# A change to a kernel

A Trainium2 kernel in raw Bass. Each change is traced through the code before it is run; then its result is given, and at the end why.

## The inputs

From the reference program:

~~~python
kernel_name = 'mk_conv_seq_d2_conv_nhwc384_r2_1a9451'
~~~

The reference program's inputs, by name, type and shape:

~~~text
x: float32 [8, 32, 32, 192]
L0_conv_w1: float32 [32, 17, 8, 24, 24, 2]
L0_conv_b1: float32 [32, 17, 8, 24, 2]
L0_conv_norm1_w: float32 [192]
L0_conv_norm1_b: float32 [192]
L0_conv_norm2_w: float32 [192]
L0_conv_norm2_b: float32 [192]
L0_conv_mlp_w1: float32 [192, 768]
L0_conv_mlp_b1: float32 [768]
L0_conv_mlp_w2: float32 [768, 192]
L0_conv_mlp_b2: float32 [192]
L1_conv_norm1_scale: float32 [192]
L1_conv_norm1_bias: float32 [192]
L1_conv_Wu: float32 [192, 192]
L1_conv_bu: float32 [192]
L1_conv_Wg: float32 [192, 192]
L1_conv_bg: float32 [192]
L1_conv_A: float32 [192, 192]
L1_conv_norm2_scale: float32 [192]
L1_conv_norm2_bias: float32 [192]
L1_conv_mlp_w1: float32 [192, 768]
L1_conv_mlp_b1: float32 [768]
L1_conv_mlp_w2: float32 [768, 192]
L1_conv_mlp_b2: float32 [192]
~~~

## The kernel

This version passes the check below. Parts that the changes do not touch are left out, as marked.

~~~python
import itertools
from contextlib import ExitStack
import numpy as np
import concourse.bass as bass
from concourse import mybir
F32 = mybir.dt.float32
F32R = mybir.dt.float32r
ALU = mybir.AluOpType
ACT = mybir.ActivationFunctionType
P = 128
B, H, W, C = 8, 32, 32, 192
WF = W // 2 + 1
NB, BS = 8, 24
HID = 4 * C
TOK = B * H * W
NT = TOK // P
TPB = NT // B
HH = P // W
HALF = C // 2
NH = NB // 2
NG = WF // 2
GT = 4
NGRP = NT // GT
GTOK = GT * P
MT = HID // P
C1 = C - P
STEPS = 8
EPS0, EPS1 = 1e-5, 1e-6
def dft_tables():
    h = np.arange(H)
    th = 2 * np.pi * np.outer(h, h) / H
    co, si = np.cos(th) / np.sqrt(H), np.sin(th) / np.sqrt(H)
    fw, iw = np.zeros((W, W)), np.zeros((W, W))
    for k in range(W // 2):
        fw[:, 2 * k] = co[:, k]
        iw[2 * k, :] = co[k] * (1 if k == 0 else 2)
        if k:
            fw[:, 2 * k + 1] = -si[:, k]
            iw[2 * k + 1, :] = -2 * si[k]
    fw[:, 1], iw[1, :] = co[:, W // 2], co[W // 2]
    eye = np.eye(HH)
    fwd_w, inv_w = np.kron(eye, fw), np.kron(eye, iw)
    fc = np.block([[co, -si], [si, co]])
    ic = np.block([[co, si], [-si, co]])
    z = np.zeros((2 * H, 2 * H))
    fwd_h = np.block([[fc, z], [z, fc]])
    inv_h = np.block([[ic, z], [z, ic]])
    fwd_h0 = np.zeros((P, 3 * 2 * H))
    fwd_h0[0:H, 0:2 * H] = fc[0:H]
    fwd_h0[2 * H:, 2 * H:4 * H] = fc
    fwd_h0[H:2 * H, 4 * H:] = fc[0:H]
    return [a.astype(np.float32) for a in (fwd_w, inv_w, fwd_h, fwd_h0, inv_h)]
def block_ones():
    s = np.zeros((NH, 2, NH, B, 2 * H))
    for n in range(NH):
        s[n, 0, n] = 1
    return s.reshape(NH, -1).astype(np.float32)
def passed(eng, sem, value):
    if not isinstance(value, int) or value > 0:
        eng.wait_ge(sem, value)
def words(tile_):
    return itertools.cycle([tile_[:, k:k + 1] for k in range(tile_.shape[1])])
def held(nc, dve, scratch, sem, value):
    passed(dve, sem, value)
    nc.vector.memset(next(scratch), 0.0)
def rolled(eng, count, body, head=1, tail=2):
    for i in range(head):
        body(i)
    with eng.Fori(head, count - tail) as i:
        body(i)
    for i in range(count - tail, count):
        body(i)
def build(nc, t, out):
    ctx = ExitStack()
    with ctx:
        X = ctx.enter_context(nc.sbuf_tensor("X", [P, NT, C], F32))
        mv = ctx.enter_context(nc.sbuf_tensor("mv", [P, NT, 2], F32))
        ident = ctx.enter_context(nc.sbuf_tensor("ident", [P, P], F32))
        F1 = nc.dram_tensor("rows_spectrum", [W, H, B, C], F32, kind="Internal").ap()
        F2 = nc.dram_tensor("rows_mixed", [B, H, W, C], F32, kind="Internal").ap()
        fourier(nc, t, X, F1, F2)
        with nc.sbuf_tensor("XS", [P, NT, C], F32) as XS:
            inverse_rows(nc, t, X, XS, mv, ident, F2)
            mlp(nc, t, "L0_conv_", "norm2_w", "norm2_b", ACT.Gelu, EPS0, XS, X, mv, ident, None)
        gated_scan(nc, t, X, mv, ident)
        mlp(nc, t, "L1_conv_", "norm2_scale", "norm2_bias", ACT.Gelu_apprx_tanh, EPS1, X, X, mv, ident, out)
def fourier(nc, t, X, F1, F2):
    with ExitStack() as ctx:
        def sb(name, shape, dt=F32):
            return ctx.enter_context(nc.sbuf_tensor(name, shape, dt))
        def sem(name):
            return ctx.enter_context(nc.semaphore(name))
        fwd_w = sb("fwd_w", [P, P])
        fwd_h = sb("fwd_h", [P, P])
        fwd_h0 = sb("fwd_h0", [P, 6 * H])
        inv_h = sb("inv_h", [P, P])
        gamma = sb("gamma", [HALF, 2])
        beta = sb("beta", [HALF, 2])
        dc = sb("dc", [HALF, 2])
        st = sb("st", [P, TPB, 6])
        mvb = sb("mvb", [P, TPB, 2])
        scratch = words(sb("scratch", [P, 16]))
        sd = sb("sd", [P, TPB])
        rs = sb("rs", [P, TPB])
        xn = [sb(f"xn{s}", [P, TPB, C]) for s in range(2)]
        d1 = [sb(f"d1{s}", [P, TPB, C]) for s in range(2)]
        d2 = sb("d2", [P, B, C])
        xh = [sb(f"xh{s}", [HALF, 2, B, 2 * H]) for s in range(2)]
        x16 = [sb(f"x16{s}", [HALF, 2, B, H]) for s in range(2)]
        S = [sb(f"S{s}", [HALF + NH, 2 * NH * B, 2 * H]) for s in range(2)]
        Wt = [sb(f"Wt{s}", [HALF + NH, 2, H, 2 * BS]) for s in range(2)]
        cross = [sb(f"cross{s}", [P, 8, BS]) for s in range(2)]
        Y = sb("Y", [P, H, BS])
        Yt = sb("Yt", [P, BS, H])
        Z = sb("Z", [P, B, 2, HALF])
        d3 = sb("d3", [P, B * C])
        ps = ctx.enter_context(nc.psum_tensor("psF", [P, 8, 512], F32))
        consts, zeroed, ones_in = sem("consts"), sem("zeroed"), sem("ones_in")
        x_in = [sem(f"x_in{s}") for s in range(2)]
        stats, aggr, eps_in, rooted, recip, normed = (sem(n) for n in ("stats", "aggr", "eps_in", "rooted", "recip", "normed"))
        rows_done, d1_done, dc_done = sem("rows_done"), sem("d1_done"), sem("dc_done")
        f1_out = [sem(f"f1_out{s}") for s in range(2)]
        d2_in, hdft, xh_done, k16_dft, k16_done = sem("d2_in"), sem("hdft"), sem("xh_done"), sem("k16_dft"), sem("k16_done")
        s_in = [sem(f"s_in{s}") for s in range(2)]
        w_in = [sem(f"w_in{s}") for s in range(2)]
        mixed, crossed, summed, turned, relu = sem("mixed"), sem("crossed"), sem("summed"), sem("turned"), sem("relu")
        inv_done, d3_done, f2_out = sem("inv_done"), sem("d3_done"), sem("f2_out")
        x_v = t["x"].rearrange("b (t hh) w c -> b (hh w) t c", hh=HH)
        f1_w = F1.rearrange("k (t hh) b c -> hh b k t c", hh=HH)
        f1_r = F1.rearrange("(g q) h b c -> g (q h) (b c)", q=4)
        f2_w = F2.rearrange("b h k c -> k h b c")
        w_v = t["L0_conv_w1"].rearrange("h k (s n) i o r -> s k (n i) h (o r)", s=2)
        b_v = t["L0_conv_b1"].rearrange("h k (s n) o r -> s k n h (o r)", s=2)
        N_CONST = 4 + 4
        UNITS = 2 * (NG + 1)
        block = ctx.enter_context(nc.Block())
        def load_weights(eng, g, s, bins=2):
            for k in range(bins):
                eng.dma_start(Wt[s][0:HALF, k], w_v[s, 2 * g + k]).then_inc(w_in[s], 16)
                eng.dma_start(Wt[s][HALF:HALF + NH, k], b_v[s, 2 * g + k]).then_inc(w_in[s], 16)
        def expand(eng, s, src, bins=2):
            for n in range(NH):
                rows = slice(n * BS, (n + 1) * BS)
                dst = S[s][rows].rearrange("p (r n b) f -> p r n b f", r=2, n=NH)[:, :, n, :, 0:bins * H]
                if bins == 2:
                    eng.dma_start(dst, src[rows]).then_inc(s_in[s], 16)
                else:
                    for r in range(2):
                        eng.dma_start(dst[:, r], src[rows, r]).then_inc(s_in[s], 16)
        @block.sync
        def _(sp):
            sp.dma_start(fwd_w[:, :], t["fwd_w"]).then_inc(consts, 16)
            sp.dma_start(fwd_h[:, :], t["fwd_h"]).then_inc(consts, 16)
            sp.dma_start(fwd_h0[:, :], t["fwd_h0"]).then_inc(consts, 16)
            sp.dma_start(inv_h[:, :], t["inv_h"]).then_inc(consts, 16)
            for s in range(2):
                sp.dma_start(gamma[:, s:s + 1], t["L0_conv_norm1_w"].rearrange("(s c o) -> s c o", s=2, o=1)[s]).then_inc(consts, 16)
                sp.dma_start(beta[:, s:s + 1], t["L0_conv_norm1_b"].rearrange("(s c o) -> s c o", s=2, o=1)[s]).then_inc(consts, 16)
            def image(i, s):
                b = 2 * i + s
                passed(sp, x_in[s], 16 * i)
                sp.dma_start(X[:, bass.ds(b * TPB, TPB), :], x_v[b]).then_inc(x_in[s], 16)
            def store_rows(i, s):
                b = 2 * i + s
                sp.wait_ge(d1_done, (b + 1) * 4)
                for hh in range(HH):
                    sp.dma_start(f1_w[hh, b], d1[s][hh * W:(hh + 1) * W]).then_inc(f1_out[s], 16)
            for s in range(2):
                image(0, s)
            with sp.Fori(1, B // 2) as i:
                for s in range(2):
                    image(i, s)
                    store_rows(i - 1, s)
            for s in range(2):
                store_rows(B // 2 - 1, s)
            for s in range(2):
                sp.wait_ge(f1_out[s], 16 * HH * B // 2)
            def spectrum_rows(g):
                sp.dma_start(d2[:, :, :], f1_r[g]).then_inc(d2_in, 16)
            def store_mixed(g):
                sp.wait_ge(d3_done, 4 * (g + 1))
                for q in range(4):
                    if not (isinstance(g, int) and g == 0 and q == 1):
                        sp.dma_start(f2_w[4 * g + q], d3[q * H:(q + 1) * H, :].rearrange("p (b c) -> p b c", b=B)).then_inc(f2_out, 16)
            spectrum_rows(0)
            sp.wait_ge(zeroed, 3)
            for s in range(2):
                sp.dma_start(S[s][HALF:HALF + NH].rearrange("p a f -> p (a f)"), t["block_ones"]).then_inc(ones_in, 16)
            for s in range(2):
                sp.wait_ge(xh_done, 4 * (s + 1))
                expand(sp, s, xh[s])
            sp.wait_ge(k16_dft, 2)
            spectrum_rows(1)
            def group(g, last=False):
                for s in range(2):
                    sp.wait_ge(mixed, 4 * (2 * g + s + 1))
                    if last:
                        load_weights(sp, g + 1, s, 1)
                        expand(sp, s, x16[s], 1)
                    else:
                        load_weights(sp, g + 1, s)
                        sp.wait_ge(xh_done, 4 * (2 * (g + 1) + s + 1))
                        expand(sp, s, xh[s])
                    if s == 0 and not (isinstance(g, int) and g == 0):
                        store_mixed(g - 1)
                if not last and not (isinstance(g, int) and g == NG - 2):
                    sp.wait_ge(hdft, 2 * 2 * (g + 2))
                    spectrum_rows(g + 2)
            group(0)
            group(1)
            with sp.Fori(2, NG - 2) as g:
                group(g)
            group(NG - 2)
            group(NG - 1, True)
            store_mixed(NG - 1)
            sp.wait_ge(d3_done, 4 * (NG + 1))
            sp.dma_start(f2_w[1], d3[0:H, :].rearrange("p (b c) -> p b c", b=B)).then_inc(f2_out, 16)
            sp.wait_ge(f2_out, 16 * 4 * NG)
        @block.gpsimd
        def _(pool):
            nc.gpsimd.memset(S[0][:, :, :], 0.0).then_inc(zeroed, 1)
        @block.scalar
        def _(act):
            for s in range(2):
                load_weights(act, 0, s)
            def root(b):
                act.wait_ge(eps_in, b + 1)
                nc.scalar.activation(sd[:, :], mvb[:, :, 1], ACT.Sqrt).then_inc(rooted, 1)
            def rows_out(i, s):
                b = 2 * i + s
                for q in range(4):
                    act.wait_ge(rows_done, 4 * b + q + 1)
                    if q == 0:
                        passed(act, f1_out[s], 16 * HH * i)
                    nc.scalar.activation(d1[s][:, 2 * q:2 * q + 2, :],
                                         ps[:, 4 * s + q, 0:2 * C].rearrange("p (t c) -> p t c", t=2),
                                         ACT.Copy).then_inc(d1_done, 1)
            def pair(i, last=False):
                root(2 * i + 1)
                rows_out(i, 0)
                if not last:
                    root(2 * i + 2)
                rows_out(i, 1)
            root(0)
            pair(0)
            with act.Fori(1, B // 2 - 1) as i:
                pair(i)
            pair(B // 2 - 1, True)
            def unit(u, bins=2):
                for j in range(4):
                    act.wait_ge(mixed, 4 * u + j + 1)
                    passed(act, summed, 4 * u + j - 1)
                    v = ps[:, j, 0:8 * 2 * BS].rearrange("p (h o r) -> p h o r", h=8, r=2)
                    for k in range(bins):
                        re, im = 2 * k * H, (2 * k + 1) * H
                        nc.scalar.activation(cross[j % 2][re:re + H], v[im:im + H, :, :, 1], ACT.Copy,
                                             scale=-1.0).then_inc(crossed, 1)
                        nc.scalar.activation(cross[j % 2][im:im + H], v[re:re + H, :, :, 1],
                                             ACT.Copy).then_inc(crossed, 1)
            unit(0)
            with act.Fori(1, 2 * NG) as u:
                unit(u)
            for u in range(2 * NG, UNITS):
                unit(u, 1)
        @block.vector
        def _(dve):
            nc.vector.memset(S[1][:, :, :], 0.0).then_inc(zeroed, 1)
            nc.vector.memset(Y[:, :, :], 0.0).then_inc(zeroed, 1)
            dve.wait_ge(consts, 16 * N_CONST)
            nc.vector.tensor_scalar(dc[:, :], beta[:, :], float(np.sqrt(H * W)), None, ALU.mult).then_inc(dc_done, 1)
            def measure(i, s):
                b = 2 * i + s
                dve.wait_ge(x_in[s], 16 * (i + 1))
                held(nc, dve, scratch, aggr, TPB * b)
                for k in range(TPB):
                    nc.vector.bn_stats(st[:, k, :], X[:, b * TPB + k, :]).then_inc(stats, 1)
                passed(dve, normed, TPB * b)
                held(nc, dve, scratch, stats, TPB * (b + 1))
                for k in range(TPB):
                    nc.vector.bn_aggr(mvb[:, k, :], st[:, k, :]).then_inc(aggr, 1)
                dve.wait_ge(aggr, TPB * (b + 1))
                nc.vector.tensor_scalar(mvb[:, :, 1], mvb[:, :, 1], EPS0, None, ALU.add).then_inc(eps_in, 1)
            def normalise(i, s):
                b = 2 * i + s
                dve.wait_ge(rooted, b + 1)
                nc.vector.reciprocal(rs[:, :], sd[:, :]).then_inc(recip, 1)
                dve.wait_ge(recip, b + 1)
                passed(dve, rows_done, 4 * (b - 1))
                for k in range(TPB):
                    nc.vector.tensor_scalar(xn[s][:, k, :], X[:, b * TPB + k, :], mvb[:, k, 0:1], rs[:, k:k + 1],
                                            ALU.subtract, ALU.mult).then_inc(normed, 1)
            def pair(i):
                for s in range(2):
                    measure(i, s)
                    normalise(i, s)
            pair(0)
            with dve.Fori(1, B // 2) as i:
                pair(i)
            def channels_out(u, s, g0=False):
                for q in range(2):
                    dve.wait_ge(hdft, 2 * u + q + 1)
                    if q == 0 and not g0:
                        dve.wait_ge(s_in[s], 16 * NH * (u // 2 if isinstance(u, int) else (u - s) // 2))
                    v = ps[0:HALF, 4 + q, :].rearrange("p (b k r h) -> p r b k h", b=4, k=2, r=2)
                    for r in range(2):
                        nc.vector.tensor_scalar(
                            xh[s][:, r, 4 * q:4 * q + 4, :].rearrange("p b (k h) -> p b k h", k=2),
                            v[:, r], gamma[:, s:s + 1], None, ALU.mult).then_inc(xh_done if not g0 else k16_done, 1)
            for s in range(2):
                channels_out(s, s, True)
                dve.wait_ge(k16_done, 7 * s + 4)
                dve.wait_ge(dc_done, 1)
                nc.vector.tensor_scalar(xh[s][:, 0, :, 0], xh[s][:, 0, :, 0], dc[:, s:s + 1], None,
                                        ALU.add).then_inc(xh_done, 4)
                dve.wait_ge(k16_dft, s + 1)
                v = ps[0:HALF, 6 + s, :].rearrange("p (b r h) -> p r b h", b=B, r=2)
                for r in range(2):
                    nc.vector.tensor_scalar(x16[s][:, r], v[:, r], gamma[:, s:s + 1], None,
                                            ALU.mult).then_inc(k16_done, 1)
                if s == 0:
                    nc.vector.tensor_scalar(dc[:, 0:1], dc[:, 0:1], 1.0, None, ALU.mult).then_inc(k16_done, 1)
            def unit(u, s, g, bins=2):
                for j in range(4):
                    dve.wait_ge(crossed, (16 * u + 4 * (j + 1)) if bins == 2 else
                                16 * 2 * NG + 8 * (u - 2 * NG) + 2 * (j + 1))
                    if j == 0:
                        passed(dve, turned, u)
                    v = ps[:, j, 0:8 * 2 * BS].rearrange("p (h o r) -> p h o r", h=8, r=2)
                    n = 2 * H * bins
                    nc.vector.tensor_tensor(Y[0:n, 8 * j:8 * j + 8, :], v[0:n, :, :, 0], cross[j % 2][0:n],
                                            ALU.add).then_inc(summed, 1)
                dve.wait_ge(summed, 4 * (u + 1))
                passed(dve, relu, u)
                nc.vector.transpose(Yt[:, :, :], Y[:, :, :].rearrange("p h o -> p o h")).then_inc(turned, 1)
                dve.wait_ge(turned, u + 1)
                passed(dve, inv_done, 4 * g)
                nc.vector.tensor_scalar(
                    Z[:, :, s, :].rearrange("p b (n o) -> p b n o", n=NH),
                    Yt[:, :, :].rearrange("p o (n b) -> p b n o", n=NH), 0.0, None, ALU.max).then_inc(relu, 1)
            def inverse_out(g):
                for j in range(4):
                    dve.wait_ge(inv_done, 4 * g + j + 1)
                    if j == 0:
                        passed(dve, f2_out, 16 * (4 * g - 1))
                    nc.vector.tensor_copy(d3[:, 384 * j:384 * j + 384], ps[:, 6 + j % 2, 0:384]).then_inc(d3_done, 1)
            def group(g):
                for s in range(2):
                    if not (isinstance(g, int) and g == NG - 1):
                        channels_out(2 * (g + 1) + s, s)
                    if s == 0 and not (isinstance(g, int) and g == 0):
                        inverse_out(g - 1)
                    unit(2 * g + s, s, g)
            group(0)
            group(1)
            with dve.Fori(2, NG - 1) as g:
                group(g)
            group(NG - 1)
            inverse_out(NG - 1)
            for s in range(2):
                unit(2 * NG + s, s, NG, 1)
            for j in range(4):
                dve.wait_ge(inv_done, 4 * NG + j + 1)
                if j == 0:
                    dve.wait_ge(f2_out, 16 * (4 * NG - 1))
                nc.vector.tensor_copy(d3[0:H, 384 * j:384 * j + 384], ps[0:H, 6 + j % 2, 0:384]).then_inc(d3_done, 1)
        @block.tensor
        def _(pe):
            pe.wait_ge(consts, 16 * N_CONST)
            def rows(i, s):
                b = 2 * i + s
                for q in range(4):
                    pe.wait_ge(normed, TPB * b + 2 * q + 2)
                    if q == 0:
                        passed(pe, d1_done, 4 * (b - 1))
                    pe.matmul(ps[:, 4 * s + q, 0:2 * C], fwd_w[:, :],
                              xn[s][:, 2 * q:2 * q + 2, :].rearrange("p t c -> p (t c)"),
                              start=True, stop=True).then_inc(rows_done, 1)
            for s in range(2):
                rows(0, s)
            with pe.Fori(1, B // 2) as i:
                for s in range(2):
                    rows(i, s)
            def columns(u, s, g):
                if s == 0:
                    pe.wait_ge(d2_in, 16 * (g + 1))
                for q in range(2):
                    if isinstance(g, int) and g == 0:
                        table = fwd_h0[:, 0:4 * H]
                        passed(pe, k16_done, 7 * s)
                    else:
                        table = fwd_h[:, :]
                        pe.wait_ge(xh_done, 4 * (u - 1) + 2 * q + 2)
                    for b in range(4):
                        mm = pe.matmul(ps[0:HALF, 4 + q, P * b:P * b + P],
                                       d2[:, 4 * q + b, HALF * s:HALF * s + HALF], table, start=True, stop=True)
                    mm.then_inc(hdft, 1)
            pe.wait_ge(d1_done, 4 * B)
            for s in range(2):
                columns(s, s, 0)
                for b in range(B):
                    mm = pe.matmul(ps[0:HALF, 6 + s, 2 * H * b:2 * H * b + 2 * H],
                                   d2[:, b, HALF * s:HALF * s + HALF], fwd_h0[:, 4 * H:], start=True, stop=True)
                mm.then_inc(k16_dft, 1)
            def products(u, s, g, bins=2):
                pe.wait_ge(s_in[s], 16 * NH * (g + 1) if bins == 2 else 16 * NH * (NG + 2))
                pe.wait_ge(w_in[s], 64 * (g + 1) if bins == 2 else 64 * NG + 32)
                if isinstance(g, int) and g == 0:
                    pe.wait_ge(ones_in, 32)
                for j in range(4):
                    passed(pe, summed, 4 * (u - 1) + j + 1)
                    for hl in range(8):
                        for k in range(bins):
                            h = 8 * j + hl
                            mm = pe.matmul(ps[2 * H * k:2 * H * k + 2 * H, j, 48 * hl:48 * hl + 48],
                                           S[s][:, :, k * H + h], Wt[s][:, k, h, :], start=True, stop=True)
                    mm.then_inc(mixed, 1)
            def inverse(g, rows=P, width=P):
                pe.wait_ge(relu, 2 * (g + 1))
                z = Z[0:rows].rearrange("p b s c -> p (b s c)")
                for j in range(4):
                    passed(pe, d3_done, 4 * g + j - 1)
                    pe.matmul(ps[0:width, 6 + j % 2, 0:384], inv_h[0:rows, 0:width], z[:, 384 * j:384 * j + 384],
                              start=True, stop=True).then_inc(inv_done, 1)
            def group(g):
                for s in range(2):
                    products(2 * g + s, s, g)
                    if not (isinstance(g, int) and g == NG - 1):
                        columns(2 * (g + 1) + s, s, g + 1)
                    if s == 0 and not (isinstance(g, int) and g == 0):
                        inverse(g - 1)
            pe.wait_ge(k16_done, 13)
            group(0)
            group(1)
            with pe.Fori(2, NG - 1) as g:
                group(g)
            group(NG - 1)
            inverse(NG - 1)
            for s in range(2):
                products(2 * NG + s, s, NG, 1)
            inverse(NG, 2 * H, H)
def inverse_rows(nc, t, X, XS, mv, ident, F2):
    with ExitStack() as ctx:
        def sb(name, shape, dt=F32):
            return ctx.enter_context(nc.sbuf_tensor(name, shape, dt))
        def sem(name):
            return ctx.enter_context(nc.semaphore(name))
        inv_w = sb("inv_w", [P, P])
        d4 = [sb(f"d4{s}", [P, TPB, C]) for s in range(2)]
        st = sb("st2", [P, TPB, 6])
        mvb = sb("mvb2", [P, TPB, 2])
        scratch = words(sb("scratch2", [P, 16]))
        filed = sem("i_filed")
        ps = ctx.enter_context(nc.psum_tensor("psI", [P, 8, 512], F32))
        consts = sem("i_consts")
        d4_in = [sem(f"d4_in{s}") for s in range(2)]
        rows_done, xs_done, stats, aggr, added = (sem(n) for n in ("i_rows", "i_xs", "i_stats", "i_aggr", "i_added"))
        f2_v = F2.rearrange("b (t hh) k c -> b (hh k) t c", hh=HH)
        block = ctx.enter_context(nc.Block())
        @block.sync
        def _(sp):
            sp.dma_start(inv_w[:, :], t["inv_w"]).then_inc(consts, 16)
            sp.dma_start(ident[:, :], t["ident"]).then_inc(consts, 16)
            def image(i, s):
                passed(sp, rows_done, 4 * (2 * i + s - 1))
                sp.dma_start(d4[s][:, :, :], f2_v[2 * i + s]).then_inc(d4_in[s], 16)
            for s in range(2):
                image(0, s)
            with sp.Fori(1, B // 2) as i:
                for s in range(2):
                    image(i, s)
            sp.wait_ge(consts, 32)
        @block.tensor
        def _(pe):
            pe.wait_ge(consts, 32)
            def image(i, s):
                pe.wait_ge(d4_in[s], 16 * (i + 1))
                passed(pe, xs_done, 4 * (2 * i + s - 1))
                for q in range(4):
                    pe.matmul(ps[:, 4 * s + q, 0:2 * C], inv_w[:, :],
                              d4[s][:, 2 * q:2 * q + 2, :].rearrange("p t c -> p (t c)"),
                              start=True, stop=True).then_inc(rows_done, 1)
            for s in range(2):
                image(0, s)
            with pe.Fori(1, B // 2) as i:
                for s in range(2):
                    image(i, s)
        @block.scalar
        def _(act):
            with act.Fori(0, B // 2) as i:
                for s in range(2):
                    b = 2 * i + s
                    for q in range(4):
                        act.wait_ge(rows_done, 4 * b + q + 1)
                        nc.scalar.activation(XS[:, bass.ds(b * TPB + 2 * q, 2), :],
                                             ps[:, 4 * s + q, 0:2 * C].rearrange("p (t c) -> p t c", t=2),
                                             ACT.Copy).then_inc(xs_done, 1)
        @block.vector
        def _(dve):
            dve.wait_ge(consts, 32)
            def image(b):
                passed(dve, aggr, TPB * b)
                for k in range(TPB):
                    if k % 2 == 0:
                        held(nc, dve, scratch, xs_done, 4 * b + k // 2 + 1)
                    nc.vector.bn_stats(st[:, k, :], XS[:, b * TPB + k, :]).then_inc(stats, 1)
                passed(dve, filed, b)
                held(nc, dve, scratch, stats, TPB * (b + 1))
                for k in range(TPB):
                    nc.vector.bn_aggr(mvb[:, k, :], st[:, k, :]).then_inc(aggr, 1)
                dve.wait_ge(aggr, TPB * (b + 1))
                nc.vector.tensor_scalar(mv[:, bass.ds(b * TPB, TPB), :], mvb[:, :, :], 1.0, None,
                                        ALU.mult).then_inc(filed, 1)
            image(0)
            with dve.Fori(1, B) as b:
                image(b)
        @block.gpsimd
        def _(pool):
            with pool.Fori(0, B) as b:
                pool.wait_ge(xs_done, 4 * (b + 1))
                nc.gpsimd.tensor_tensor(X[:, bass.ds(b * TPB, TPB), :], X[:, bass.ds(b * TPB, TPB), :],
                                        XS[:, bass.ds(b * TPB, TPB), :], ALU.add).then_inc(added, 1)
def split_weights(nc, act, dve_side, raw_hi_lo, loaded, count, hi_done, lo_done):
    eng, side = act, dve_side
    for n, (raw, hi, lo) in enumerate(raw_hi_lo):
        if side == "hi":
            if n == 0:
                eng.wait_ge(loaded, count)
            nc.scalar.activation(hi, raw, ACT.Copy).then_inc(hi_done, 1)
        else:
            eng.wait_ge(hi_done, n + 1)
            nc.vector.tensor_tensor(lo, raw, hi.bitcast(F32), ALU.subtract).then_inc(lo_done, 1)
def mlp(nc, t, pre, wname, bname, gelu, eps, SRC, X, mv, ident, out):
    with ExitStack() as ctx:
        def sb(name, shape, dt=F32):
            return ctx.enter_context(nc.sbuf_tensor(pre + name, shape, dt))
        def sem(name):
            return ctx.enter_context(nc.semaphore(pre + name))
# ... lines 538 to 554 left out
        scratch = words(sb("scratch", [P, 16]))
        filed = sem("filed")
        ps = ctx.enter_context(nc.psum_tensor(pre + "ps", [P, 8, 512], F32))
        TB, RB, AB = 0, 2, 4
        (loaded, w_hi, w_lo, eps_in, rooted, recip, normed, tposed, y_done, t_hi, t_lo, fc1, act1, h_hi, h_lo, fc2,
         parted, x_done, stats, aggr, biased) = (sem(n) for n in (
             "loaded", "w_hi", "w_lo", "eps_in", "rooted", "recip", "normed", "tposed", "y_done", "t_hi", "t_lo",
             "fc1", "act1", "h_hi", "h_lo", "fc2", "parted", "x_done", "stats", "aggr", "biased"))
        stored = sem("stored")
        N = NGRP
        col = lambda v, a, b: t[v][a:b].rearrange("(c o) -> c o", o=1)
# ... lines 566 to 580 left out
        def _(sp):
            with nc.allow_non_contiguous_dma(reason="bias columns"):
                for dst, src in loads:
                    sp.dma_start(dst, src).then_inc(loaded, 16)
            if out is not None:
                o_v = out.rearrange("b (t hh) w c -> (hh w) (b t) c", hh=HH)
                def store(i):
                    sp.wait_ge(x_done, GT * (i + 1))
                    sp.dma_start(o_v[:, bass.ds(GT * i, GT), :], X[:, bass.ds(GT * i, GT), :]).then_inc(stored, 16)
                with sp.Fori(0, N) as i:
                    store(i)
                sp.wait_ge(stored, 16 * N)
            sp.wait_ge(loaded, 16 * len(loads))
        @block.gpsimd
        def _(pool):
            pool.wait_ge(loaded, 16 * len(loads))
            with pool.Fori(0, N) as i:
                pool.wait_ge(normed, GT * (i + 1))
                for k in range(GT):
                    nc.gpsimd.tensor_tensor(X[:, GT * i + k, :], X[:, GT * i + k, :], b2[:, :],
                                            ALU.add).then_inc(biased, 1)
        @block.scalar
        def _(act):
            act.wait_ge(eps_in, 1)
            nc.scalar.activation(sd[:, :], sd[:, :], ACT.Sqrt).then_inc(rooted, 1)
            split_weights(nc, act, "hi", splits, loaded, 16 * len(loads), w_hi, w_lo)
            def channels(i):
                for k in range(2):
                    act.wait_ge(tposed, 2 * i + k + 1)
                    passed(act, t_lo, 2 * (i - 1) + k + 1)
                    nc.scalar.activation(y[:, k, :], ps[:, TB + k, :], ACT.Identity, bias=bet[:, k:k + 1],
                                         scale=gam[:, k:k + 1]).then_inc(y_done, 1)
                for k, dst in enumerate((thi, tst)):
                    act.wait_ge(y_done, 2 * i + k + 1)
                    passed(act, fc1, MT * i)
                    nc.scalar.activation(dst[:, :], y[:, k, :], ACT.Copy).then_inc(t_hi, 1)
            def hidden(i, m):
                n = MT * i + m
                act.wait_ge(fc1, n + 1)
                passed(act, h_lo, n - 2)
                nc.scalar.activation(hf[:, m % 3, :], ps[:, RB + m % 2, :], gelu,
                                     bias=b1[:, m:m + 1]).then_inc(act1, 1)
            def high(i, m):
                n = MT * i + m
                act.wait_ge(act1, n + 1)
                if m == 0:
                    passed(act, fc2, GT * i)
                nc.scalar.activation(hhi[:, m, :], hf[:, m % 3, :], ACT.Copy).then_inc(h_hi, 1)
            def group(i):
                channels(i)
                for m in range(MT):
                    hidden(i, m)
                    if m:
                        high(i, m - 1)
                high(i, MT - 1)
            rolled(act, N, group, 1, 0)
        @block.vector
        def _(dve):
            nc.vector.tensor_scalar(sd[:, :], mv[:, :, 1], eps, None, ALU.add).then_inc(eps_in, 1)
            dve.wait_ge(rooted, 1)
            nc.vector.reciprocal(rs[:, :], sd[:, :]).then_inc(recip, 1)
            dve.wait_ge(recip, 1)
            def normalise(i):
                passed(dve, tposed, 2 * i)
                for k in range(GT):
                    n = GT * i + k
                    for to, fr in ((slice(0, C), slice(0, C)), (slice(C, 2 * P), slice(P, C))):
                        ins = nc.vector.tensor_scalar(xn[:, k, to], SRC[:, n, fr], mv[:, n, 0:1],
                                                      rs[:, bass.ds(n, 1)], ALU.subtract, ALU.mult)
                    ins.then_inc(normed, 1)
            normalise(0)
            split_weights(nc, dve, "lo", splits, loaded, 16 * len(loads), w_hi, w_lo)
            def low_channels(i):
                dve.wait_ge(t_hi, 2 * i + 1)
                nc.vector.tensor_tensor(tlo[:, :], y[:, 0, :], thi[:, :].bitcast(F32), ALU.subtract).then_inc(t_lo, 1)
                dve.wait_ge(t_hi, 2 * i + 2)
                nc.vector.tensor_tensor(tst[C1:P, :], y[C1:P, 1, :], tst[C1:P, :].bitcast(F32),
                                        ALU.subtract).then_inc(t_lo, 1)
            def low_hidden(i, m):
                dve.wait_ge(h_hi, MT * i + m + 1)
                nc.vector.tensor_tensor(hlo[:, m, :], hf[:, m % 3, :], hhi[:, m, :].bitcast(F32),
                                        ALU.subtract).then_inc(h_lo, 1)
            def output(i, k):
                n = GT * i + k
                dve.wait_ge(fc2, n + 1)
                dve.wait_ge(biased, n + 1)
                passed(dve, x_done, n - 1)
                nc.vector.tensor_tensor(part[:, k % 2, :], ps[:, AB + k, 0:C], X[:, n, :], ALU.add).then_inc(parted, 1)
                dve.wait_ge(parted, n + 1)
                nc.vector.tensor_tensor(X[:, n, :], ps[:, AB + k, C:2 * C], part[:, k % 2, :],
                                        ALU.add).then_inc(x_done, 1)
            def measure(i, k):
                if out is None:
                    n = GT * i + k
                    if k == 0:
                        passed(dve, aggr, GT * i)
                    held(nc, dve, scratch, x_done, n + 1)
                    nc.vector.bn_stats(st[:, k, :], X[:, n, :]).then_inc(stats, 1)
            def collect(i):
                if out is None:
                    passed(dve, filed, i)
                    held(nc, dve, scratch, stats, GT * (i + 1))
                    for k in range(GT):
                        nc.vector.bn_aggr(mvb[:, k, :], st[:, k, :]).then_inc(aggr, 1)
                    dve.wait_ge(aggr, GT * (i + 1))
                    nc.vector.tensor_scalar(mv[:, bass.ds(GT * i, GT), :], mvb[:, :, :], 1.0, None,
                                            ALU.mult).then_inc(filed, 1)
            def group(i):
                head = isinstance(i, int) and i == 0
                low_channels(i)
                if not (isinstance(i, int) and i == N - 1):
                    normalise(i + 1)
                for m in range(MT):
                    if not head and m < GT:
                        output(i - 1, m)
                    if not head and 1 <= m <= GT:
                        measure(i - 1, m - 1)
                    low_hidden(i, m)
                if not head:
                    collect(i - 1)
# ... lines 701 to 707 left out
        def _(pe):
            pe.wait_ge(w_hi, len(splits))
            def turn(i):
                for k in range(2):
                    passed(pe, y_done, 2 * (i - 1) + k + 1)
                    for j in range(GT):
                        if k == 0:
                            pe.wait_ge(normed, GT * i + j + 1)
                            src = xn[:, j, 0:P]
                        else:
                            src = xn[:, j, P:2 * P]
                        mm = pe.transpose(ps[:, TB + k, P * j:P * j + P], src, ident[:, :])
                    mm.then_inc(tposed, 1)
            def first(i):
                for m in range(MT):
                    n = MT * i + m
                    cut = slice(P * m, P * m + P)
                    passed(pe, act1, n - 1)
                    terms = [(w1h[:, 0, cut], thi), (w1l[:, 0, cut], thi), (w1h[:, 1, cut], tst),
                             (w1l[:, 1, cut], tst), (w1h[:, 0, cut], tlo)]
                    if m == 0:
                        pe.wait_ge(t_hi, 2 * i + 1)
                    for q, (w, x) in enumerate(terms):
                        if m == 0 and q == 2:
                            pe.wait_ge(t_lo, 2 * i + 2)
                        mm = pe.matmul(ps[:, RB + m % 2, :], w, x[:, :], start=(q == 0), stop=(q == 4))
                    mm.then_inc(fc1, 1)
            def second(i):
                passed(pe, x_done, GT * i)
                for m in range(MT):
                    pe.wait_ge(h_lo, MT * i + m + 1)
                    for k in range(GT):
                        cut = slice(P * k, P * k + P)
                        full = (hhi[:, m, cut], w2hl[:, m].rearrange("p a c -> p (a c)"), ps[:, AB + k, 0:2 * C])
                        low = (hlo[:, m, cut], w2hl[:, m, 0, :], ps[:, AB + k, C:2 * C])
                        for n, (x, w, o) in enumerate((full, low) if m == 0 else (low, full)):
                            mm = pe.matmul(o, x, w, start=(m == 0 and n == 0), stop=(m == MT - 1 and n == 1),
                                           skip_group_check=True)
                        if m == MT - 1:
                            mm.then_inc(fc2, 1)
            turn(0)
            pe.wait_ge(w_lo, len(splits))
            first(0)
            def group(i):
                turn(i + 1)
                second(i)
                first(i + 1)
            rolled(pe, N - 1, group, 1, 0)
            second(N - 1)
def gated_scan(nc, t, X, mv, ident):
    pre = "L1_conv_"
    with ExitStack() as ctx:
        def sb(name, shape, dt=F32):
            return ctx.enter_context(nc.sbuf_tensor("sc_" + name, shape, dt))
        def sem(name):
            return ctx.enter_context(nc.semaphore("sc_" + name))
        NSET = NT // (2 * GT)
        raw = sb("raw", [P, 3, 6, P])
        wh, wl = sb("wh", [P, 3, 6, P], F32R), sb("wl", [P, 3, 6, P], F32R)
        U, G, A = 0, 1, 2
# ... lines 768 to 779 left out
        scratch = words(sb("scratch", [P, 16]))
        filed = sem("filed")
        ps = ctx.enter_context(nc.psum_tensor("sc_ps", [P, 8, 512], F32))
        loaded, zeroed, w_hi, w_lo, eps_in, rooted, recip, stats, aggr, turned_back = (sem(n) for n in (
            "loaded", "zeroed", "w_hi", "w_lo", "eps_in", "rooted", "recip", "stats", "aggr", "turned_back"))
        x_done = sem("x_done")
        names = ("normed", "tposed", "y_done", "y_hi", "y_lo", "mm", "u_out", "g_out", "fixed", "mult", "h_done",
                 "h_hi", "h_lo")
        Q = [{n: sem(f"{n}{c}") for n in names} for c in range(2)]
# ... lines 789 to 801 left out
        MM = 3 * (2 + STEPS - 1)
        HL = 3 * (STEPS - 1)
        block = ctx.enter_context(nc.Block())
        @block.sync
        def _(sp):
            sp.wait_ge(zeroed, 1)
            for dst, src in loads:
                sp.dma_start(dst, src).then_inc(loaded, 16)
            sp.wait_ge(loaded, 16 * len(loads))
        @block.gpsimd
        def _(pool):
            nc.gpsimd.memset(raw[:, :, :, :], 0.0).then_inc(zeroed, 1)
        def tile_of(j):
            return 0 if j < 2 else 1
        @block.scalar
        def _(act):
            act.wait_ge(eps_in, 1)
            nc.scalar.activation(sd[:, :], sd[:, :], ACT.Sqrt).then_inc(rooted, 1)
            split_weights(nc, act, "hi", splits, loaded, 16 * len(loads), w_hi, w_lo)
            def channels(i, c):
                q = Q[c]
                for j in range(3):
                    act.wait_ge(q["tposed"], 3 * i + j + 1)
                    k = tile_of(j)
                    nc.scalar.activation(hid[c][:, j, :], ps[:, 3 * c + j, :], ACT.Identity, bias=bet[:, k:k + 1],
                                         scale=gam[:, k:k + 1]).then_inc(q["y_done"], 1)
                for j in range(3):
                    act.wait_ge(q["y_done"], 3 * i + j + 1)
                    nc.scalar.activation(hi[c][:, j, :], hid[c][:, j, :], ACT.Copy).then_inc(q["y_hi"], 1)
            def branch(i, c, dst, bias, func, base, done):
                q = Q[c]
                for j in range(3):
                    act.wait_ge(q["mm"], MM * i + base + j + 1)
                    k = tile_of(j)
                    nc.scalar.activation(dst[c][:, j, :], ps[:, 3 * c + j, :], func,
                                         bias=bias[:, k:k + 1]).then_inc(q[done], 1)
            def high(i, c, s):
                q = Q[c]
                act.wait_ge(q["mm"], MM * i + 3 * (s + 2))
                for j in range(3):
                    if s == 0:
                        act.wait_ge(q["fixed"], 3 * i + j + 1)
                        nc.scalar.activation(hi[c][:, j, :], nfix[c][:, j, :], ACT.Copy,
                                             scale=-1.0).then_inc(q["h_hi"], 1)
                    else:
                        act.wait_ge(q["h_done"], HL * i + 3 * (s - 1) + j + 1)
                        nc.scalar.activation(hi[c][:, j, :], hid[c][:, j, :], ACT.Copy).then_inc(q["h_hi"], 1)
            with act.Fori(0, NSET // 2) as i:
                for c in range(2):
                    channels(i, c)
                for c in range(2):
                    branch(i, c, prod, bu, ACT.Identity, 0, "u_out")
                for c in range(2):
                    branch(i, c, gate, bg, ACT.Sigmoid, 3, "g_out")
                    high(i, c, 0)
                for s in range(1, STEPS - 1):
                    for c in range(2):
                        high(i, c, s)
        @block.vector
        def _(dve):
            nc.vector.tensor_scalar(sd[:, :], mv[:, :, 1], EPS1, None, ALU.add).then_inc(eps_in, 1)
            dve.wait_ge(rooted, 1)
            nc.vector.reciprocal(rs[:, :], sd[:, :]).then_inc(recip, 1)
            dve.wait_ge(recip, 1)
            def normalise(i, c):
                q = Q[c]
                passed(dve, q["tposed"], 3 * i)
                for j in range(GT):
                    for k in range(2):
                        n = (2 * i + c) * 2 * GT + GT * k + j
                        for to, fr in ((slice(P * k, P * k + P), slice(0, P)),
                                       (slice(2 * P + C1 * k, 2 * P + C1 * k + C1), slice(P, C))):
                            ins = nc.vector.tensor_scalar(xn[c][:, j, to], X[:, n, fr], mv[:, n, 0:1],
                                                          rs[:, bass.ds(n, 1)], ALU.subtract, ALU.mult)
                        ins.then_inc(q["normed"], 1)
            for c in range(2):
                normalise(0, c)
            split_weights(nc, dve, "lo", splits, loaded, 16 * len(loads), w_hi, w_lo)
            def low_channels(i, c):
                q = Q[c]
                for j in range(3):
                    dve.wait_ge(q["y_hi"], 3 * i + j + 1)
                    nc.vector.tensor_tensor(lo[c][:, j, :], hid[c][:, j, :], hi[c][:, j, :].bitcast(F32),
                                            ALU.subtract).then_inc(q["y_lo"], 1)
            def fix(i, c):
                q = Q[c]
                for j in range(3):
                    dve.wait_ge(q["u_out"], 3 * i + j + 1)
                    dve.wait_ge(q["g_out"], 3 * i + j + 1)
                    nc.vector.scalar_tensor_tensor(nfix[c][:, j, :], gate[c][:, j, :], 1.0, prod[c][:, j, :],
                                                   ALU.subtract, ALU.mult).then_inc(q["fixed"], 1)
                for j in range(3):
                    dve.wait_ge(q["h_hi"], HL * i + j + 1)
                    nc.vector.scalar_tensor_tensor(lo[c][:, j, :], nfix[c][:, j, :], -1.0, hi[c][:, j, :].bitcast(F32),
                                                   ALU.mult, ALU.subtract).then_inc(q["h_lo"], 1)
            def step(i, c, s):
                q = Q[c]
                def update(j):
                    n = HL * i + 3 * (s - 1) + j + 1
                    dve.wait_ge(q["mm"], MM * i + 3 * (s + 1) + j + 1)
                    nc.vector.tensor_tensor(prod[c][:, j, :], ps[:, 3 * c + j, :], gate[c][:, j, :],
                                            ALU.mult).then_inc(q["mult"], 1)
                    dve.wait_ge(q["mult"], n)
                    nc.vector.tensor_tensor(hid[c][:, j, :], prod[c][:, j, :], nfix[c][:, j, :],
                                            ALU.subtract).then_inc(q["h_done"], 1)
                def low(j):
                    dve.wait_ge(q["h_hi"], HL * i + 3 * s + j + 1)
                    nc.vector.tensor_tensor(lo[c][:, j, :], hid[c][:, j, :], hi[c][:, j, :].bitcast(F32),
                                            ALU.subtract).then_inc(q["h_lo"], 1)
# ... lines 911 to 919 left out
            def finish(i, c):
# ... lines 921 to 938 left out
                dve.wait_ge(aggr, 2 * GT * (m + 1))
                nc.vector.tensor_scalar(mv[:, bass.ds(m * 2 * GT, 2 * GT), :], mvb[:, :, :], 1.0, None,
                                        ALU.mult).then_inc(filed, 1)
            def both(i):
                last = isinstance(i, int) and i == NSET // 2 - 1
# ... lines 944 to 959 left out
            def turn(i, c):
                q = Q[c]
                for j in range(3):
                    for k in range(GT):
                        if j == 0:
                            pe.wait_ge(q["normed"], 2 * GT * i + 2 * k + 2)
                        mm = pe.transpose(ps[:, 3 * c + j, P * k:P * k + P], xn[c][:, k, P * j:P * j + P], ident[:, :])
                    mm.then_inc(q["tposed"], 1)
# ... lines 968 to 1001 left out
                    def ready(j, q=q):
                        if j == 0:
                            pe.wait_ge(q["y_lo"], 3 * i + 3)
# ... lines 1005 to 1007 left out
                    def ready(j, q=q):
                        pe.wait_ge(q["u_out"], 3 * i + j + 1)
# ... lines 1010 to 1013 left out
                        def ready(j, q=q):
                            if j == 0:
                                pe.wait_ge(q["h_lo"], HL * i + 3 * s)
# ... lines 1017 to 1020 left out
_OUT = (B, H, W, C)
def kernel(**inputs):
    import concourse.bacc as _bacc
    from concourse.bass_utils import run_bass_kernel_spmd as _run
    nc = _bacc.Bacc("TRN2", target_bir_lowering=False, num_devices=1)
    arrays = {k: np.ascontiguousarray(v) for k, v in inputs.items()}
    arrays |= dict(zip(("fwd_w", "inv_w", "fwd_h", "fwd_h0", "inv_h"), dft_tables()))
    arrays |= {"block_ones": block_ones(), "ident": np.eye(P, dtype=np.float32)}
    t = {k: nc.dram_tensor(f"in_{k}", a.shape, mybir.dt.from_np(a.dtype), kind="ExternalInput").ap()
         for k, a in arrays.items()}
    out = nc.dram_tensor("out_0", _OUT, F32, kind="ExternalOutput").ap()
# ... lines 1032 to 1035 left out
~~~

## The check

Each version is built for the chip and then run in the instruction-level simulator with its race detector on. The run must end, and the outputs must be finite and agree with the reference within bounds. A version can fail by a data race, a semaphore race, a deadlock, NaN or inf, wrong values, a read of memory that it has not written, or a refusal by the build. The simulator fills memory that was never written with NaN and refuses most reads of bytes that still belong to an earlier tile. The race detector takes semaphore waits and drains, with what follows from them, as order. Queue order serves between TensorE's matmuls and transposes, except in the row-tile case below; on another engine it does not order a compute instruction's write after an earlier compute instruction's read, whatever the distance. It also counts as data races, when nothing orders them, two engines on one PSUM bank and 32-partition quadrant, reads included; two matmuls from different row tiles of one tiling mode into one bank and quadrant; and two Pool instructions in which different Q7 cores both read or both write the same 16 partitions, the cores being counted from each operand's start partition. A wait on an engine's compute instruction covers its earlier compute instructions. Most reads of SBUF or PSUM bytes last written under another tensor's name are refused, padding included.

## Change 1, to the kernel above

~~~diff
--- before.py
+++ after.py
@@ -115,7 +115,7 @@
         Z = sb("Z", [P, B, 2, HALF])
         d3 = sb("d3", [P, B * C])
         ps = ctx.enter_context(nc.psum_tensor("psF", [P, 8, 512], F32))
-        consts, zeroed, ones_in = sem("consts"), sem("zeroed"), sem("ones_in")
+        consts, zeroed, ones_in, row_table = sem("consts"), sem("zeroed"), sem("ones_in"), sem("row_table")
         x_in = [sem(f"x_in{s}") for s in range(2)]
         stats, aggr, eps_in, rooted, recip, normed = (sem(n) for n in ("stats", "aggr", "eps_in", "rooted", "recip", "normed"))
         rows_done, d1_done, dc_done = sem("rows_done"), sem("d1_done"), sem("dc_done")
@@ -131,7 +131,7 @@
         f2_w = F2.rearrange("b h k c -> k h b c")
         w_v = t["L0_conv_w1"].rearrange("h k (s n) i o r -> s k (n i) h (o r)", s=2)
         b_v = t["L0_conv_b1"].rearrange("h k (s n) o r -> s k n h (o r)", s=2)
-        N_CONST = 4 + 4
+        N_CONST = 3 + 4
         UNITS = 2 * (NG + 1)
         block = ctx.enter_context(nc.Block())
         def load_weights(eng, g, s, bins=2):
@@ -149,13 +149,7 @@
                         eng.dma_start(dst[:, r], src[rows, r]).then_inc(s_in[s], 16)
         @block.sync
         def _(sp):
-            sp.dma_start(fwd_w[:, :], t["fwd_w"]).then_inc(consts, 16)
-            sp.dma_start(fwd_h[:, :], t["fwd_h"]).then_inc(consts, 16)
-            sp.dma_start(fwd_h0[:, :], t["fwd_h0"]).then_inc(consts, 16)
-            sp.dma_start(inv_h[:, :], t["inv_h"]).then_inc(consts, 16)
-            for s in range(2):
-                sp.dma_start(gamma[:, s:s + 1], t["L0_conv_norm1_w"].rearrange("(s c o) -> s c o", s=2, o=1)[s]).then_inc(consts, 16)
-                sp.dma_start(beta[:, s:s + 1], t["L0_conv_norm1_b"].rearrange("(s c o) -> s c o", s=2, o=1)[s]).then_inc(consts, 16)
+            sp.dma_start(fwd_w[:, :], t["fwd_w"]).then_inc(row_table, 16)
             def image(i, s):
                 b = 2 * i + s
                 passed(sp, x_in[s], 16 * i)
@@ -218,9 +212,17 @@
             sp.wait_ge(f2_out, 16 * 4 * NG)
         @block.gpsimd
         def _(pool):
-            nc.gpsimd.memset(S[0][:, :, :], 0.0).then_inc(zeroed, 1)
+            for s in range(2):
+                nc.gpsimd.memset(S[s][:, :, :], 0.0).then_inc(zeroed, 1)
+            nc.gpsimd.memset(Y[:, :, :], 0.0).then_inc(zeroed, 1)
         @block.scalar
         def _(act):
+            act.dma_start(fwd_h[:, :], t["fwd_h"]).then_inc(consts, 16)
+            act.dma_start(fwd_h0[:, :], t["fwd_h0"]).then_inc(consts, 16)
+            act.dma_start(inv_h[:, :], t["inv_h"]).then_inc(consts, 16)
+            for s in range(2):
+                act.dma_start(gamma[:, s:s + 1], t["L0_conv_norm1_w"].rearrange("(s c o) -> s c o", s=2, o=1)[s]).then_inc(consts, 16)
+                act.dma_start(beta[:, s:s + 1], t["L0_conv_norm1_b"].rearrange("(s c o) -> s c o", s=2, o=1)[s]).then_inc(consts, 16)
             for s in range(2):
                 load_weights(act, 0, s)
             def root(b):
@@ -264,10 +266,6 @@
                 unit(u, 1)
         @block.vector
         def _(dve):
-            nc.vector.memset(S[1][:, :, :], 0.0).then_inc(zeroed, 1)
-            nc.vector.memset(Y[:, :, :], 0.0).then_inc(zeroed, 1)
-            dve.wait_ge(consts, 16 * N_CONST)
-            nc.vector.tensor_scalar(dc[:, :], beta[:, :], float(np.sqrt(H * W)), None, ALU.mult).then_inc(dc_done, 1)
             def measure(i, s):
                 b = 2 * i + s
                 dve.wait_ge(x_in[s], 16 * (i + 1))
@@ -296,6 +294,8 @@
             pair(0)
             with dve.Fori(1, B // 2) as i:
                 pair(i)
+            dve.wait_ge(consts, 16 * N_CONST)
+            nc.vector.tensor_scalar(dc[:, :], beta[:, :], float(np.sqrt(H * W)), None, ALU.mult).then_inc(dc_done, 1)
             def channels_out(u, s, g0=False):
                 for q in range(2):
                     dve.wait_ge(hdft, 2 * u + q + 1)
@@ -319,7 +319,7 @@
                                             ALU.mult).then_inc(k16_done, 1)
                 if s == 0:
                     nc.vector.tensor_scalar(dc[:, 0:1], dc[:, 0:1], 1.0, None, ALU.mult).then_inc(k16_done, 1)
-            def unit(u, s, g, bins=2):
+            def sums(u, s, bins=2):
                 for j in range(4):
                     dve.wait_ge(crossed, (16 * u + 4 * (j + 1)) if bins == 2 else
                                 16 * 2 * NG + 8 * (u - 2 * NG) + 2 * (j + 1))
@@ -329,6 +329,7 @@
                     n = 2 * H * bins
                     nc.vector.tensor_tensor(Y[0:n, 8 * j:8 * j + 8, :], v[0:n, :, :, 0], cross[j % 2][0:n],
                                             ALU.add).then_inc(summed, 1)
+            def rectify(u, s, g):
                 dve.wait_ge(summed, 4 * (u + 1))
                 passed(dve, relu, u)
                 nc.vector.transpose(Yt[:, :, :], Y[:, :, :].rearrange("p h o -> p o h")).then_inc(turned, 1)
@@ -345,11 +346,12 @@
                     nc.vector.tensor_copy(d3[:, 384 * j:384 * j + 384], ps[:, 6 + j % 2, 0:384]).then_inc(d3_done, 1)
             def group(g):
                 for s in range(2):
+                    sums(2 * g + s, s)
                     if not (isinstance(g, int) and g == NG - 1):
                         channels_out(2 * (g + 1) + s, s)
                     if s == 0 and not (isinstance(g, int) and g == 0):
                         inverse_out(g - 1)
-                    unit(2 * g + s, s, g)
+                    rectify(2 * g + s, s, g)
             group(0)
             group(1)
             with dve.Fori(2, NG - 1) as g:
@@ -357,7 +359,8 @@
             group(NG - 1)
             inverse_out(NG - 1)
             for s in range(2):
-                unit(2 * NG + s, s, NG, 1)
+                sums(2 * NG + s, s, 1)
+                rectify(2 * NG + s, s, NG)
             for j in range(4):
                 dve.wait_ge(inv_done, 4 * NG + j + 1)
                 if j == 0:
@@ -365,7 +368,7 @@
                 nc.vector.tensor_copy(d3[0:H, 384 * j:384 * j + 384], ps[0:H, 6 + j % 2, 0:384]).then_inc(d3_done, 1)
         @block.tensor
         def _(pe):
-            pe.wait_ge(consts, 16 * N_CONST)
+            pe.wait_ge(row_table, 16)
             def rows(i, s):
                 b = 2 * i + s
                 for q in range(4):
@@ -395,6 +398,7 @@
                                        d2[:, 4 * q + b, HALF * s:HALF * s + HALF], table, start=True, stop=True)
                     mm.then_inc(hdft, 1)
             pe.wait_ge(d1_done, 4 * B)
+            pe.wait_ge(consts, 16 * N_CONST)
             for s in range(2):
                 columns(s, s, 0)
                 for b in range(B):
~~~

### Trace

1. Hunks in order.
- New semaphore `row_table`.
- `N_CONST` goes from 8 to 7.
- SP keeps only the `fwd_w` load, now on `row_table`. The other seven constant loads move to ACT, on `consts`.
- Pool now zeroes `S[0]`, `S[1]` and `Y`, each raising `zeroed`. The two DVE memsets go.
- DVE's `consts` wait and the `dc` computation move after the image loop.
- DVE `unit` is split into `sums` (PSUM banks 0-3, `cross`, `Y`) and `rectify` (`Y`, `Yt`, `Z`). In `group`, `sums` precedes `channels_out` (banks 4-5, `xh`) and `inverse_out` (banks 6-7, `d3`).
- The tail calls both halves in a row.
- PE waits `row_table` first and `consts` before the g=0 columns.

2. Constant counts. ACT issues `fwd_h`, `fwd_h0`, `inv_h`, two gamma columns and two beta columns, so 7 DMAs and 112. `16 * N_CONST` = 112 is the full count, so no partial mix of DMAs can meet the wait. `row_table` has one DMA and its wait is 16. ACT is an HWDGE issuer and these are plain fp32 copies, so they are legal there.

3. Readers of the constants. `fwd_w` is read only by PE `rows`, after `pe.wait_ge(row_table, 16)`. `fwd_h`, `fwd_h0` and `inv_h` are read by `columns`, the k16 matmuls and `inverse`, all after the new `pe.wait_ge(consts, ...)`. `beta` is read by the `dc` op and `gamma` by `channels_out` and the x16 ops, all after DVE's relocated wait. Image-phase DVE ops use `X`, `st`, `mvb`, `sd`, `rs`, `xn` and `scratch`, none of which is a constant. ACT computes with no constant. Every reader keeps a wait.

4. `dc`: is it written before use? The op raises `dc_done`, and `dve.wait_ge(dc_done, 1)` still precedes the add that takes `dc[:, s:s + 1]`. The later in-place scaling of `dc[:, 0:1]` raises `k16_done`, and the s=1 `dve.wait_ge(k16_done, 11)` covers it. Unchanged and ordered.

5. `zeroed`: three Pool increments, and SP waits 3, which needs all three. The memsets target three tensors, so no two write the same bytes. SP then writes `S` (block ones, expand). PE reads `S` only after `s_in`, and at g=0 after `ones_in` 32. `S[1]` is thereby covered although its writer moved engine.

6. `Y`: can DVE's first `sums` write overtake the Pool memset? DVE no longer has its own memset ahead in its queue, and no direct `zeroed` wait. The chain is `crossed` >= 4, from ACT after `mixed` >= 1, from PE after `s_in[0]` >= 64, from SP DMAs issued after `sp.wait_ge(zeroed, 3)`. That includes the `Y` memset, so semaphores order the two.

7. First group, new DVE order: `sums(0)`, `channels_out(2)`, `rectify(0)`, `sums(1)`, `channels_out(3)`, `rectify(1)`. Does `sums(0)` need anything `channels_out(2)` supplies? PE `products(0)` waits `k16_done` 13 (4+2+1 for s=0, 4+2 for s=1, raised before `group(0)`), `s_in[0]` 64, `w_in[0]` 64 (four ACT DMAs) and `ones_in` 32. None lies behind it. PE then runs `columns(2)`, which waits `d2_in` 32 and `xh_done` 6, then 8; after the two `dc` adds `xh_done` is 8. `spectrum_rows(1)` on SP waits only `k16_dft` 2. `channels_out(2)` then gets `hdft` 5 and 6, and `s_in[0]` 64.

8. u=1. `products(1)` bank j waits `summed` j+1, raised by `sums(0)`. It needs `s_in[1]` 64, from SP's opening expand. `columns(3)` waits `xh_done` 10 and 12; `channels_out(2)` raises 8 to 12. SP `group(0)` at s=0 waits `mixed` 4 and `xh_done` 12, at s=1 `mixed` 8 and 16. No cycle appears.

9. Middle trip, g=3. PE: `products(6)`, `columns(8)`, `inverse(2)`, `products(7)`, `columns(9)`. DVE: `sums(6)`, `channels_out(8)`, `inverse_out(2)`, `rectify(6)`, `sums(7)`, and so on. `products(6)` needs `s_in[0]` 256, SP's expand in its group 2, which waited `xh_done` 28 from DVE's group 2. `columns(8)` waits `xh_done` 30 and 32, from `channels_out(7)` in DVE's group 2. `inverse(2)` waits `relu` 6, raised by `rectify(5)`. `inverse_out(2)` waits `inv_done` 9 to 12 and `f2_out` 112, the stores of group 1, which SP issues in its group 2 after `xh_done` 28. `rectify(6)` waits `inv_done` 12. All supply is earlier.

10. Does `sums(u)` overwrite `Y` before the previous transpose read it? The j=0 wait `passed(dve, turned, u)` moved with the write; `turned` reaches u when `rectify(u-1)` transposed. For u=7 it needs 7, which `rectify(6)` supplies before `sums(7)` in the queue. `rectify` waits `summed` 4(u+1) before reading `Y`, `relu` u before rewriting `Yt`, and `inv_done` 4g before rewriting `Z`.

11. Banks. Could the earlier `sums` read meet ACT or PE on bank j? ACT's reads of bank j finish by `crossed` 16u+4(j+1), which DVE awaits. PE's next write there waits `summed` 4u+j+1. ACT's next read follows that write's `mixed`. `cross[j % 2]` is rewritten only after `summed` 4u+j-1, the sum two steps back. For banks 4 and 5, PE `columns(u)` waits `xh_done` 4(u-1)+2q+2, both reads of that bank by `channels_out(u-1)`. `xh_done` is still raised in order by DVE alone, so these counts keep their meaning. Banks 6 and 7 stay tied by `d3_done` and `inv_done`.

12. `xh` rewrite: `channels_out(2(g+1)+s)` waits `s_in[s]` 64(g+1), the completed expand of group g, so the reading DMAs are done. Its new position does not weaken this.

13. Tail. With NG=8, `group(7)` skips `channels_out`. Then come `inverse_out(7)`, `sums(16)` with `crossed` 256+2(j+1), `rectify(16)` with `inv_done` 32, and the same for u=17. PE `products(16)` needs `s_in[0]` 640: eight full expands give 512, plus eight half DMAs, 128. `w_in` is 512+32 = 544. Z's closing reader, `inverse(8)`, waits `relu` 18. Counts agree. `sums` writes 64 partitions of `Y`; the rest holds earlier data, and only 64 rows of `Z` are read.

14. Weighing. The riskiest access is DVE's first `Y` write against the Pool memset; `sp.wait_ge(zeroed, 3)` closes it through `s_in`, `mixed` and `crossed`. The reordering keeps each wait beside the access it guards, and no cycle was found. The forecast is a pass, with the remaining doubt on slot timing in the Fori loops that cannot be run here.

Verdict before the run: it passes the check (chance of passing: 90 in 100).

### Result

The version passed the check.

## Why change 1 passed

A near version deadlocked:

~~~text
DeadlockException: Deadlock detected!
simulate(): machine quiescent with 18 timeline(s) still parked — deadlock:
  Core 0: DVE waits for PE, PE waits for DVE.
  The program has branches, so an instruction said to be still to come may never run.
  Core 0: DVE is stuck at I-1013 (TensorScalarPtr, kernel.py:338): inv_done (Sem131) is 2 and must be >= 4. PE I-1617 (Matmult, kernel.py:426) would add 1, but PE is stuck at it; 17 more instructions would add to it.
[cut]
~~~

From that version to this one:

~~~diff
--- before.py
+++ after.py
@@ -350,7 +350,7 @@
                     if not (isinstance(g, int) and g == NG - 1):
                         channels_out(2 * (g + 1) + s, s)
-                    rectify(2 * g + s, s, g)
                     if s == 0 and not (isinstance(g, int) and g == 0):
                         inverse_out(g - 1)
+                    rectify(2 * g + s, s, g)
             group(0)
             group(1)
~~~

The place where the split could most easily have broken is the order inside DVE's `group`: `inverse_out(g - 1)` must come before `rectify(2 * g + s, s, g)` when `s == 0`. Before it rewrites `Z`, `rectify` runs `passed(dve, inv_done, 4 * g)`, so all four matmuls of `inverse(g - 1)` must be done. PE's `inverse` has only two banks, `6 + j % 2`, and runs `passed(pe, d3_done, 4 * g + j - 1)`. For its own g = 0 the matmul at j = 2 needs `d3_done` 1, which only the first `tensor_copy` of `inverse_out(0)` raises.

The near version put `rectify` first. At g = 1 it needs `inv_done` 4. PE issues j = 0 and 1 and stops at j = 2, so `inv_done` stays at 2, as the message says ("is 2 and must be >= 4"). DVE never reaches `inverse_out(0)`. The message names the DVE wait and PE's Matmult I-1617; that I-1617 is the j = 2 matmul waiting on `d3_done` is likely, since the rest is cut.

The rule comes from the code: DVE issues in program order, so a wait may not stand ahead of the DVE instructions that let PE satisfy it. This version drains first. The kernel before the change was protected the same way, with `inverse_out(g - 1)` ahead of `unit`.

On a chip. No chip run of this version is shown, and a pass in the simulator leaves that open.

The trace in hindsight. Step 9 decides the case: it lists `inverse_out(2)` before `rectify(6)` and finds `inv_done` 12 supplied. It passes over the link that makes this order necessary. PE's `inverse(2)` at j = 2 waits `d3_done` 4·2 + 2 − 1 = 9, which the first copy of `inverse_out(2)` raises. Step 11 mentions only that banks 6 and 7 are "tied by d3_done and inv_done".

Step 14 names the first `Y` write as the riskiest access; step 6 closes that one soundly, but the near run shows the drain order was the tighter spot. The pass settles, for the simulator, the doubt left about the Fori loops. No step rested on left-out lines.

To carry over. When a consumer on one engine is split and reordered, check each wait on another engine's count: if that engine can finish only after this queue drains its banks, the drain must stand ahead of the wait.
